# A change to a kernel

A Trainium2 kernel in raw Bass. Each change is traced through the code before it is run; then its result is given, and at the end why.

## The inputs

From the reference program:

~~~python
kernel_name = 'mk_adaln_ffn_d2_seqx_r4_42d1ac'
~~~

The reference program's inputs, by name, type and shape:

~~~text
x: float32 [16, 256, 256]
condB_zX: float32 [16]
condB_zY: float32 [16]
condB_zR: float32 [16]
itok_B_0_8: int32 [16]
L0_ffn_W_fc: float32 [1024, 256]
L0_ffn_b_fc: float32 [1024]
L0_ffn_A_fc: float32 [16, 256]
L0_ffn_B_fc: float32 [1024, 16]
L0_ffn_W_proj: float32 [256, 1024]
L0_ffn_b_proj: float32 [256]
L0_ffn_A_proj: float32 [16, 1024]
L0_ffn_B_proj: float32 [256, 16]
L1_cond_W1: float32 [10, 256, 64]
L1_cond_b1: float32 [10, 64]
L1_cond_W2: float32 [10, 64, 256]
L1_cond_b2: float32 [10, 256]
L1_cond_gamma: float32 [10, 256]
L1_cond_beta: float32 [10, 256]
L1_ffn_W_qkv: float32 [256, 768]
L1_ffn_b_qkv: float32 [768]
L1_ffn_W_gate: float32 [256, 8]
L1_ffn_b_gate: float32 [8]
L1_ffn_W_experts: float32 [8, 256, 256]
L1_ffn_b_experts: float32 [8, 256]
~~~

## The kernel

This version passes the check below. Parts that the changes do not touch are left out, as marked.

~~~python
from contextlib import ExitStack
import concourse.bass as bass
from concourse import mybir
ALU = mybir.AluOpType
ACT = mybir.ActivationFunctionType
AX = mybir.AxisListType
F32 = mybir.dt.float32
F32R = mybir.dt.float32r
BF16 = mybir.dt.bfloat16
I32 = mybir.dt.int32
P = 128
B, S, D = 16, 256, 256
F = 1024
H, HD = 16, 16
E = 8
# ... lines 16 to 18 left out
BT = 2
TOK = BT * S
STEPS = B // BT
NT = TOK // P
DC = D // P
FC = F // P
NH = BT * H
NG = NH // 4
VW = HD + 1
QMAX, QMIN = 127.0, -128.0
MAGIC = 1.5 * 2.0**23
LN_EPS = 1e-5
# ... lines 31 to 57 stand in the diff
    eng.wait_ge(sem, value)
def block_kernel(nc, a, out):
    scr = nc.dram_tensor("qk_parts", (2, 3, D, TOK), BF16, kind="Internal").ap()
    ctx = ExitStack()
    with ctx:
        top = [(nc.sbuf_base + 63) // 64 * 64]
        def sb(name, shape, dt=F32, at=None):
            n = 1
            for s in shape[1:]:
                n *= s
            n = (n * (2 if dt == BF16 else 4) + 63) // 64 * 64
            if at is None:
                at = top[0]
                top[0] += n
            t = nc.alloc_sbuf_tensor_at(name, shape, dt, offset=at)
            return t
# ... lines 74 to 77 left out
        def sem(name):
            return ctx.enter_context(nc.semaphore(name))
        ident = sb("ident", [P, P])
# ... lines 81 to 85 left out
        bex = sb("bex", [64, D], F32R)
        bias_cols = sb("bias_cols", [P, 12])
# ... lines 88 to 95 stand in the diff
        qk_parts = sb("qk_parts_sb", [P, 3, 4, TOK], BF16, at=h_at)
        qk_at = region(2 * H * TOK * 2)
        qs = sb("qs", [P, H, TOK], BF16, at=qk_at)
        ks = sb("ks", [P, H, TOK], BF16, at=qk_at + H * TOK * 2)
        act_h, act_l = sb("act_h", [P, DC, TOK], F32R), sb("act_l", [P, DC, TOK], F32R)
        x = sb("x", [P, NT, D + 2])
        u_at, d_at, t_at = region(4096), region(4096), region(4096)
        up = sb("up", [P, NT, D], at=u_at)
        wraw = sb("wraw", [P, 2, BT, D], at=u_at)
        y = sb("y", [P, NT, D], at=u_at)
        dn = sb("dn", [P, NT, D], at=d_at)
# ... lines 107 to 112 stand in the diff
        acc = sb("acc", [P, NT, D])
# ... lines 114 to 120 stand in the diff
        rden = sb("rden", [P, 2, 4, 1])
        nm = sb("nm", [P, 4, 2])
        bc = sb("bc", [P, BT, 3, D])
        w1_h, w1_l = sb("w1_h", [P, BT, DC, P], F32R), sb("w1_l", [P, BT, DC, P], F32R)
        w2_h, w2_l = sb("w2_h", [P, BT, D], F32R), sb("w2_l", [P, BT, D], F32R)
        b1c = sb("b1c", [P, BT])
        st = sb("st", [P, NT, 6])
        mv = sb("mv", [P, NT, 2])
        ve, rsd, rst = sb("ve", [P, NT]), sb("rsd", [P, NT]), sb("rst", [P, NT])
        lg, ge, gt, g2 = (sb(n, [P, NT, E]) for n in ("lg", "ge", "gt", "g2"))
        eq, s1, s2, cmb = (sb(n, [P, NT, E]) for n in ("eq", "s1", "s2", "cmb"))
# ... lines 132 to 144 left out
        b_fcn = sb("b_fcn", [P, FC, R], at=qk_at + 23616)
        b_pjn = sb("b_pjn", [P, DC, R], at=qk_at + 24128)
        bt_pj = sb("bt_pj", [R, D], at=qk_at + 24256)
        bias_rows = sb("bias_rows", [12, P], at=qk_at + 25600)
        bex_raw = sb("bex_raw", [64, D], at=qk_at + 26112)
# ... lines 150 to 160 stand in the diff
        bex_loaded = sem("bex_loaded")
        bex_zeroed = sem("bex_zeroed")
# ... lines 163 to 171 left out
        v_step = sem("v_step")
        p_step = sem("p_step")
# ... lines 174 to 179 stand in the diff
        h_ready = sem("h_ready")
        x1_ready = sem("x1_ready")
        xb2_ready = sem("xb2_ready")
        lang_loaded = sem("lang_loaded")
        lang_split = sem("lang_split")
# ... lines 185 to 191 stand in the diff
        parts_ready = sem("parts_ready")
        scr_written = sem("scr_written")
        qk_loaded = [sem(f"qk_loaded{b}") for b in range(BT)]
# ... lines 195 to 198 left out
        moe_added = sem("moe_added")
        gen_full = sem("gen_full")
        main_step = sem("main_step")
        att_step = sem("att_step")
        s_ready = sem("s_ready")
# ... lines 204 to 210 stand in the diff
        ot_used = sem("ot_used")
        att_added = sem("att_added")
        stored = sem("stored")
        settled = {n: sem(f"settled_{n}") for n in ("sp", "pool", "pe", "dve")}
        def settle(eng, name):
            eng.sem_inc(settled[name], 1)
        DONE = {}
        for c in range(DC):
            DONE[("CT", c)] = (at_ready, 3 * DC, c)
            DONE[("XT", c)] = (at_ready, 3 * DC, DC + c)
            DONE[("ZT", c)] = (at_ready, 3 * DC, 2 * DC + c)
        for f in range(FC):
            DONE[("FC", f)] = (g_ready, FC, f)
        for t in range(NT):
            DONE[("PJ", t)] = (x1_ready, NT, t)
# ... lines 226 to 234 stand in the diff
            eng.wait_ge(gen_full, k * NU + UNITS.index(unit) + 1)
# ... lines 236 to 243 stand in the diff
            sp.dma_start(wfc_n[:], a["L0_ffn_W_fc"].rearrange("(c p) d -> p c d", p=P)).then_inc(w_loaded, 16)
            sp.dma_start(a_fc[:], a["L0_ffn_A_fc"]).then_inc(lora_loaded, 16)
            sp.dma_start(b_fcn[:], a["L0_ffn_B_fc"].rearrange("(c p) r -> p c r", p=P)).then_inc(lora_loaded, 16)
            sp.dma_start(wpj_n[:], a["L0_ffn_W_proj"].rearrange("(c p) f -> p c f", p=P)).then_inc(w_loaded, 16)
            sp.dma_start(a_pj[:], a["L0_ffn_A_proj"]).then_inc(lora_loaded, 16)
            sp.dma_start(b_pjn[:], a["L0_ffn_B_proj"].rearrange("(c p) r -> p c r", p=P)).then_inc(lora_loaded, 16)
            sp.dma_start(bias_rows[0:8, :], a["L0_ffn_b_fc"].rearrange("(c p) -> c p", p=P)).then_inc(bias_loaded, 16)
            sp.dma_start(bias_rows[8:12, :], a["L1_ffn_b_qkv"][0:2 * D].rearrange("(c p) -> c p", p=P)).then_inc(bias_loaded, 16)
            for dst, src in ((bpj_bc[:], a["L0_ffn_b_proj"]), (bvg_bc[:, 0:D], a["L1_ffn_b_qkv"][2 * D:3 * D]),
                             (bvg_bc[:, D:D + E], a["L1_ffn_b_gate"])):
                sp.dma_start(dst, src.partition_broadcast(P)).then_inc(bias_loaded, 16)
            for i, n in enumerate(("condB_zX", "condB_zY", "condB_zR")):
                sp.dma_start(z_all[:, i, :], a[n].partition_broadcast(P)).then_inc(bias_loaded, 16)
            sp.dma_start(wqkv_n[:], a["L1_ffn_W_qkv"].rearrange("(c p) n -> p c n", p=P)).then_inc(rest_loaded, 16)
            sp.dma_start(wg_n[:], a["L1_ffn_W_gate"].rearrange("(c p) n -> p c n", p=P)).then_inc(rest_loaded, 16)
            for c in range(DC):
                sp.dma_start(wex_n[:, c], a["L1_ffn_W_experts"][:, c * P:(c + 1) * P, :].rearrange("e p f -> p e f"))\
                    .then_inc(rest_loaded, 16)
            sp.wait_ge(bex_zeroed, 1)
# ... lines 263 to 271 stand in the diff
                                         min_val=0, max_val=L - 1)
                    w1 = a["L1_cond_W1"][bass.ds(lang, 1)].rearrange("l (c p) a -> p (l c) a", p=P)
                    w2 = a["L1_cond_W2"][bass.ds(lang, 1)].rearrange("l a h -> (l a) h")
                    b1 = a["L1_cond_b1"][bass.ds(lang, 1)].rearrange("l a -> a l")
                    for half in range(2):
                        sp.dma_start(wraw[:, 0, b].rearrange("p (c m) -> p c m", c=DC)[:, :, half * A:(half + 1) * A], w1)\
                            .then_inc(lang_loaded, 16)
                        sp.dma_start(wraw[half * A:(half + 1) * A, 1, b], w2).then_inc(lang_loaded, 16)
                        with nc.allow_non_contiguous_dma(reason="one bias for each partition"):
                            sp.dma_start(b1c[half * A:(half + 1) * A, b:b + 1], b1).then_inc(lang_loaded, 16)
# ... lines 282 to 298 stand in the diff
                        for c in range(8):
                            sp.dma_start(dst[16 * c:16 * c + 16, :, b * S:(b + 1) * S],
# ... lines 301 to 312 stand in the diff
            nc.gpsimd.memset(ident[:], 0.0).then_inc(p_step, 1)
            nc.gpsimd.memset(bex_raw[:], 0.0).then_inc(bex_zeroed, 1)
            pool.wait_ge(p_step, 1)
            nc.gpsimd.affine_select(out=ident[:], in_=ident[:], compare_op=ALU.not_equal, fill=1.0, base=0,
# ... lines 317 to 319 left out
            nc.gpsimd.memset(val[:], 0.0).then_inc(p_step, 1)
            pool.wait_ge(p_step, 2)
            nc.gpsimd.memset(val[:, :, 0:H * VW].rearrange("p t (h w) -> p t h w", w=VW)[:, :, :, HD:VW], 1.0)
            nc.gpsimd.memset(cs[:].bitcast(F32), 0.0).then_inc(consts_made, 1)
            for i in range(2):
# ... lines 325 to 333 stand in the diff
                def link(ins):
                    n[0] += 1
                    ins.then_inc(p_step, 1)
                    pool.wait_ge(p_step, base + n[0])
                    settle(pool, "pool")
                wait(pool, x1_ready, k * NT)
# ... lines 340 to 344 left out
                wait(pool, at_ready, k * 3 * DC)
                settle(pool, "pool")
                for b in range(BT):
                    t0, t1 = 2 * b, 2 * b + 1
                    pool.dma_start(up[1:P, t0], xs[b, 0:P - 1]).then_inc(x_loaded, 16)
                    pool.dma_start(up[0:1, t0], xs[b, 1:2]).then_inc(x_loaded, 16)
                    pool.dma_start(up[:, t1], xs[b, P - 1:2 * P - 1]).then_inc(x_loaded, 16)
                    pool.dma_start(dn[:, t0], xs[b, 1:P + 1]).then_inc(x_loaded, 16)
                    pool.dma_start(dn[0:P - 1, t1], xs[b, P + 1:2 * P]).then_inc(x_loaded, 16)
                    pool.dma_start(dn[P - 1:P, t1], xs[b, 2 * P - 2:2 * P - 1]).then_inc(x_loaded, 16)
                nc.gpsimd.tensor_copy(z_cur[:], z_all[:, :, bass.ds(k * BT, BT)])
                pool.wait_ge(x_loaded, 16 * 14 * (k + 1))
                settle(pool, "pool")
# ... lines 358 to 392 stand in the diff
                main(k)
        @block.tensor
        def _(pe):
            def mm(o, l, r, start=True, stop=True):
                return pe.matmul(o, l, r, start=start, stop=stop)
# ... lines 398 to 404 left out
            def bank():
                wait(pe, setup_ev, job[0] - 7)
# ... lines 407 to 417 left out
            pe.wait_ge(bias_loaded, 16 * 8)
            o = bank()
            pe.transpose(o[:, 0:12], bias_rows[:], ident[0:12, 0:12]).then_inc(setup_pe, 1)
# ... lines 421 to 440 left out
            for f2 in range(FC // 2):
                o = bank()
                for i in range(2):
                    f = 2 * f2 + i
                    for c in range(DC):
                        ins = pe.transpose(o[:, i * D + c * P:i * D + (c + 1) * P],
                                           tq1[:, c * F + f * P:c * F + (f + 1) * P], ident[:])
                ins.then_inc(setup_pe, 1)
            pe.wait_ge(setup_ev, job[0])
            pe.wait_ge(wts_ready, 1)
# ... lines 451 to 466 stand in the diff
                    else:
                        pe.wait_ge(z_ready, (k + 1) * NT)
                        src = y
                    for t in range(NT):
                        ins = pe.transpose(o[:, t * P:(t + 1) * P], src[:, t, i * P:(i + 1) * P], ident[:])
                elif kind == "FC":
                    pe.wait_ge(at_ready, k * 3 * DC + DC)
# ... lines 474 to 476 left out
                elif kind == "PJ":
                    pe.wait_ge(h_ready, (k + 1) * FC)
# ... lines 479 to 482 left out
                elif kind == "A1":
                    pe.wait_ge(at_ready, k * 3 * DC + 2 * DC)
# ... lines 485 to 490 left out
                elif kind == "A2":
# ... lines 492 to 494 left out
                    ins = mm(o[:, 0:D], rs[:, tok], w2_l[:, i // 2], False, True)
                elif kind == "V":
                    pe.wait_ge(at_ready, (k + 1) * 3 * DC)
                    tok = slice(i * P, (i + 1) * P)
                    for c in range(DC):
                        ins = mm3(o[:, 0:D + E], act_h[:, c, tok], act_l[:, c, tok], wvg_h[:, c], wvg_l[:, c],
                                  c == 0, c == DC - 1)
                elif kind == "QK":
                    w = slice(i * P, (i + 1) * P)
                    for c in range(DC):
                        ins = mm3(o[:], wqk_h[:, c, w], wqk_l[:, c, w], act_h[:, c], act_l[:, c], c == 0, c == DC - 1)
                elif kind == "CB":
                    pe.wait_ge(comb_ready, k + 1)
                    settle(pe, "pe")
                    for t in range(NT):
                        ins = pe.transpose(o[0:64, t * P:(t + 1) * P], cs[:, t].bitcast(F32), ident[:])
# ... lines 511 to 521 left out
            def scores(j, n):
# ... lines 523 to 536 stand in the diff
                                           prob[:, n % 2, qt, kt * P:(kt + 1) * P], ident[:])
                ins.then_inc(pt_full, 1)
# ... lines 539 to 575 stand in the diff
        def _(act):
            def hi(dst, src):
                nc.scalar.activation(dst, src, ACT.Copy).then_inc(hi_ready, 1)
# ... lines 579 to 583 left out
            for c in range(DC):
                for half in range(2):
                    act.wait_ge(setup_pe, 12 + 2 * c + half + 1)
                    hi(wfc_h[:, c, half * 512:(half + 1) * 512], banks[(12 + 2 * c + half) % 8][:])
            for f2 in range(FC // 2):
                act.wait_ge(setup_pe, 16 + f2 + 1)
                hi(wpj_h[:, 2 * f2:2 * f2 + 2], banks[(16 + f2) % 8][:].rearrange("p (f o) -> p f o", f=2))
# ... lines 591 to 597 stand in the diff
                    full(act, k, u)
                    wait(act, h_ready, k * FC + i - 1)
                    signal(nc.scalar.activation(gel[:, i % 2], psum(u)[:], ACT.Gelu, bias=bias_cols[:, i:i + 1]), u)
                elif kind == "A1":
                    full(act, k, u)
                    act.wait_ge(lang_loaded, 16 * 18 * (k + 1))
                    for b in range(BT):
                        tok = slice(b * S, (b + 1) * S)
                        ins = nc.scalar.activation(r1[:, tok], psum(u)[:, tok], ACT.Relu, bias=b1c[:, b:b + 1])
                    signal(ins, u)
# ... lines 608 to 615 stand in the diff
                elif kind == "CB":
                    full(act, k, u)
                    signal(nc.scalar.activation(cbt[:], psum(u)[0:64, :], ACT.Copy), u)
            def exps(j, n):
# ... lines 620 to 642 stand in the diff
        def _(dve):
            n0 = [0]
            def link0(ins):
                n0[0] += 1
                ins.then_inc(v_step, 1)
                dve.wait_ge(v_step, n0[0])
            for half in range(2):
                dve.wait_ge(setup_pe, half + 1)
                nc.vector.tensor_copy(bt_fc[:, half * 512:(half + 1) * 512], banks[half][0:R, :]).then_inc(setup_ev, 1)
            dve.wait_ge(setup_pe, 3)
            nc.vector.tensor_copy(bt_pj[:], banks[2][0:R, 0:D]).then_inc(setup_ev, 1)
            dve.wait_ge(setup_pe, 4)
# ... lines 655 to 660 stand in the diff
                                        apply_absolute_value=True).then_inc(amax_part, 1)
            def quantized(i, w, low_rank):
# ... lines 663 to 673 left out
                for jb in range(4):
                    b = 4 + 4 * i + jb
                    dve.wait_ge(setup_pe, b + 1)
                    dst = (tq2 if i == 0 else tq1)
                    ins = nc.vector.scalar_tensor_tensor(dst[:, jb * 512:(jb + 1) * 512], banks[b % 8][:], 2.0,
# ... lines 679 to 682 left out
            dve.sem_inc(eff_ready, 1)
            quantized(1, wpj_n, 1)
            dve.sem_inc(eff_ready, 1)
# ... lines 686 to 689 left out
            for jb in range(8):
                dve.wait_ge(hi_ready, 4 + jb + 1)
                o = banks[(12 + jb) % 8]
                if jb < 4:
                    c, half = divmod(jb, 2)
                    w = slice(half * 512, (half + 1) * 512)
                    ins = nc.vector.tensor_tensor(wfc_l[:, c, w], o[:], wfc_h[:, c, w].bitcast(F32), ALU.subtract)
                else:
                    f = 2 * (jb - 4)
                    ins = nc.vector.tensor_tensor(wpj_l[:, f:f + 2], o[:].rearrange("p (f o) -> p f o", f=2),
                                                  wpj_h[:, f:f + 2].bitcast(F32), ALU.subtract)
                ins.then_inc(setup_ev, 1)
            nc.vector.tensor_tensor(wex_l[:], wex_n[:], wex_h[:].bitcast(F32), ALU.subtract)
            dve.wait_ge(bex_loaded, 64)
            link0(nc.vector.tensor_copy(bex[:], bex_raw[:]))
            nc.vector.tensor_tensor(bex[32:64], bex_raw[32:64], bex[32:64].bitcast(F32), ALU.subtract)\
# ... lines 706 to 715 stand in the diff
                ins.then_inc(main_step, 1)
# ... lines 717 to 724 stand in the diff
                    dve.wait_ge(g_ready, k * FC + i + 1)
                    link(k, nc.vector.tensor_copy(hid_h[:, i], gel[:, i % 2]))
                    nc.vector.tensor_tensor(hid_l[:, i], gel[:, i % 2], hid_h[:, i].bitcast(F32), ALU.subtract)\
# ... lines 728 to 732 left out
                elif kind == "A1":
                    dve.wait_ge(r1_ready, k + 1)
                    link(k, nc.vector.tensor_copy(rs[:], r1[:]))
                    nc.vector.tensor_tensor(rs[A:P], r1[A:P], rs[A:P].bitcast(F32), ALU.subtract).then_inc(rs_ready, 1)
# ... lines 737 to 744 left out
                elif kind == "V":
                    full(dve, k, u)
                    nc.vector.tensor_tensor(val[:, i, 0:H * VW].rearrange("p (h w) -> p h w", w=VW)[:, :, 0:HD],
                                            o[:, 0:D].rearrange("p (h d) -> p h d", d=HD),
                                            bvg_bc[:, 0:D].rearrange("p (h d) -> p h d", d=HD), ALU.add)
# ... lines 750 to 776 stand in the diff
                return v.unsqueeze(2).to_broadcast([P, NT, E])
            def gate_shift(k):
                dve.wait_ge(v_ready, (k + 1) * NT)
                link(k, nc.vector.tensor_reduce(gm[:], lg[:], AX.X, ALU.max))
                nc.vector.tensor_tensor(lg[:], lg[:], wide(gm[:]), ALU.subtract).then_inc(lg_ready, 1)
            def gate_top2(k):
                dve.wait_ge(ge_ready, k + 1)
                link(k, nc.vector.tensor_reduce(gm[:], ge[:], AX.X, ALU.add))
                link(k, nc.vector.reciprocal(gm[:], gm[:]))
                link(k, nc.vector.tensor_tensor(gt[:], ge[:], wide(gm[:]), ALU.mult))
                for g, s in ((gt, s1), (g2, s2)):
                    link(k, nc.vector.tensor_reduce(gm[:], g[:], AX.X, ALU.max))
                    link(k, nc.vector.tensor_tensor(eq[:], g[:], wide(gm[:]), ALU.is_equal))
                    link(k, nc.vector.tensor_tensor(eq[:], eq[:], rank_row[:].unsqueeze(1).to_broadcast([P, NT, E]),
                                                    ALU.mult))
                    link(k, nc.vector.tensor_reduce(gm[:], eq[:], AX.X, ALU.max))
                    link(k, nc.vector.tensor_tensor(s[:], eq[:], wide(gm[:]), ALU.is_equal))
                    if g is gt:
                        link(k, nc.vector.scalar_tensor_tensor(g2[:], s1[:], -2.0, gt[:], ALU.mult, ALU.add))
                link(k, nc.vector.tensor_tensor(s1[:], s1[:], s2[:], ALU.add))
                link(k, nc.vector.tensor_tensor(cmb[:], s1[:], gt[:], ALU.mult))
                nc.vector.tensor_copy(cs[:, :, 0:E], cmb[:])
                link(k, nc.vector.tensor_copy(cs[:, :, 32:32 + E], cmb[:]))
                nc.vector.tensor_tensor(cs[:, :, E:2 * E], cmb[:], cs[:, :, 0:E].bitcast(F32), ALU.subtract)
                nc.vector.tensor_tensor(cs[:, :, 32 + E:32 + 2 * E], cmb[:], cs[:, :, 0:E].bitcast(F32), ALU.subtract)\
                    .then_inc(comb_ready, 1)
            def split_languages(k):
                dve.wait_ge(lang_loaded, 16 * 18 * (k + 1))
                w1 = wraw[:, 0].rearrange("p b (c m) -> p b c m", c=DC)
                nc.vector.tensor_copy(w1_h[:], w1)
                link(k, nc.vector.tensor_copy(w2_h[:], wraw[:, 1]))
                nc.vector.tensor_tensor(w1_l[:], w1, w1_h[:].bitcast(F32), ALU.subtract)
                nc.vector.tensor_tensor(w2_l[:], wraw[:, 1], w2_h[:].bitcast(F32), ALU.subtract).then_inc(lang_split, 1)
            def normalize(k):
                link(k, nc.vector.tensor_scalar(ve[:], mv[:, :, 1], LN_EPS, None, ALU.add))
                link(k, nc.vector.tensor_scalar(rsd[:].bitcast(I32), ve[:].bitcast(I32), -0.5, RSQRT_SEED,
                                                ALU.mult, ALU.add))
                for _ in range(4):
                    link(k, nc.vector.scalar_tensor_tensor(rst[:], rsd[:], -0.5, rsd[:], ALU.mult, ALU.mult))
# ... lines 816 to 830 stand in the diff
                s[0] += 1
                ins.then_inc(att_step, 1)
                dve.wait_ge(att_step, j * A_STEP + s[0])
# ... lines 834 to 875 stand in the diff
        "L0_ffn_B_fc", "L0_ffn_W_proj", "L0_ffn_b_proj", "L0_ffn_A_proj", "L0_ffn_B_proj", "L1_cond_W1",
# ... lines 877 to 891 left out
~~~

## The check

Each version is built for the chip and then run in the instruction-level simulator with its race detector on. The run must end, and the outputs must be finite and agree with the reference within bounds. A version can fail by a data race, a semaphore race, a deadlock, NaN or inf, wrong values, a read of memory that it has not written, or a refusal by the build. The simulator fills memory that was never written with NaN and refuses most reads of bytes that still belong to an earlier tile.

## Change 1, to the kernel above

~~~diff
--- before.py
+++ after.py
@@ -31,27 +31,40 @@
 RSQRT_SEED = 1597463007.0
 Q_PART = (0, 0, 1, 1, 0, 2, 1, 2)
 K_PART = (0, 1, 0, 1, 2, 0, 2, 1)
-FFN_UNITS = [("CT", c) for c in range(DC)] + [("FC", f) for f in range(FC)]
-MID_UNITS = (
-    [("PJ", t) for t in range(NT)]
+FREE_WORK = [("W", 0), ("ST", 0), ("SPLIT", 0), ("LN", 0)]
+SLOTTED = (
+    [("W", 0), ("ST", 0)]
+    + [("CT", c) for c in range(DC)]
+    + [("FC", f) for f in range(FC)]
+    + [("PJ", t) for t in range(NT)]
     + [("XT", c) for c in range(DC)]
-    + [("A1", 0)]
+    + [("SPLIT", 0), ("A1", 0)]
     + [("A2", t) for t in range(NT)]
+    + [("LN", 0)]
     + [("ZT", c) for c in range(DC)]
+    + [("QK", m) for m in range(4)]
+    + [("V", t) for t in range(NT)]
 )
-END_UNITS = [("V", t) for t in range(NT)] + [("QK", m) for m in range(4)] + [("CB", 0)]
-for _t in range(NT):
-    END_UNITS += [("MB", _t)] + [("ME", 4 * _t + q) for q in range(4)]
-UNITS = FFN_UNITS + MID_UNITS + END_UNITS
+EXPERTS = [("ME", 0), ("ME", 1), ("ME", 2), ("CB", 0), ("ME", 3), ("MB", 0)]
+for _t in range(1, NT):
+    EXPERTS += [("ME", 4 * _t + q) for q in range(4)] + [("MB", _t)]
+UNITS = [u for u in SLOTTED + EXPERTS if u not in FREE_WORK]
 NU = len(UNITS)
-SLOT = {("CT", 0): 1, ("CT", 1): 1, ("PJ", 0): 5, ("PJ", 1): 8, ("PJ", 2): 11, ("PJ", 3): 14,
-        ("XT", 0): 17, ("XT", 1): 17, ("A1", 0): 19, ("A2", 0): 21, ("A2", 1): 21, ("A2", 2): 22,
-        ("A2", 3): 22, ("ZT", 0): 28, ("ZT", 1): 28}
-for _f in range(FC):
-    SLOT[("FC", _f)] = 3
-SPLIT_SLOT = 4
-LN_SLOT = 23
-NSLOT = NH + 3
+FIRST_SLOT = {"W": [0], "ST": [3], "CT": [4, 4], "FC": [6] * 8, "PJ": [8, 10, 12, 14], "XT": [15, 15],
+              "SPLIT": [15], "A1": [17], "A2": [18, 18, 19, 19], "LN": [19], "ZT": [24, 24],
+              "QK": [26, 28, 30, 32], "V": [35, 35, 36, 36]}
+SLOT = {(kind, i): n for kind, at in FIRST_SLOT.items() for i, n in enumerate(at)}
+NSLOT = NH + 5
+BANK = {}
+for _i, _u in enumerate(u for u in UNITS if u not in EXPERTS):
+    BANK[_u] = 6 + _i % 2
+for _i, _u in enumerate(EXPERTS):
+    BANK[_u] = (0, 1, 6, 7)[_i % 4]
+def before(u):
+    at = UNITS.index(u)
+    for i in range(at - 1, at - NU - 1, -1):
+        if BANK[UNITS[i]] == BANK[u]:
+            return UNITS[i], i < 0
 def wait(eng, sem, value):
     if isinstance(value, int) and value <= 0:
         return
@@ -88,8 +101,8 @@
         bpj_bc = sb("bpj_bc", [P, D])
         bvg_bc = sb("bvg_bc", [P, D + E])
         rank_row = sb("rank_row", [P, E])
-        z_all = sb("z_all", [P, 3, B])
-        z_cur = sb("z_cur", [P, 3, BT])
+        z_all = sb("z_all", [P, 4, B])
+        z_cur = sb("z_cur", [P, 4, BT])
         h_at = region(2 * FC * TOK * 4)
         hid_h = sb("hid_h", [P, FC, TOK], F32R, at=h_at)
         hid_l = sb("hid_l", [P, FC, TOK], F32R, at=h_at + FC * TOK * 4)
@@ -107,6 +120,7 @@
         xb2 = sb("xb2", [P, NT, D], at=d_at)
         lap = sb("lap", [P, NT, D], at=t_at)
         gel = sb("gel", [P, 2, TOK], at=t_at)
+        qf = sb("qf", [P, 2, TOK], at=t_at)
         r1 = sb("r1", [P, TOK], at=t_at)
         rs = sb("rs", [P, TOK], F32R, at=t_at + TOK * 4)
         x1 = sb("x1", [P, NT, D])
@@ -114,7 +128,6 @@
         val = sb("val", [P, NT, H * VW + 16])
         p_at, pts_at = region(4096), region(4096)
         prob = sb("prob", [P, 2, 2, S], at=p_at)
-        qf = sb("qf", [P, 2, TOK], at=p_at)
         pts = sb("pts", [P, 2, 2, S], at=pts_at)
         ovs = sb("ovs", [P, S])
         tmp = sb("tmp", [P, 2, 4, HD])
@@ -150,11 +163,11 @@
         bt_fc = sb("bt_fc", [R, F], at=p_at)
         a_pj = sb("a_pj", [R, F], at=pts_at)
         banks = [ctx.enter_context(nc.psum_tensor(f"bank{i}", [P, 512], F32)) for i in range(8)]
-        sc = banks[0:3]
-        pt = banks[3:5]
-        ov = banks[5]
-        gen = banks[6:8]
+        sc = banks[0:2]
+        pt = banks[2:4]
+        ov = banks[4:6]
         w_loaded = sem("w_loaded")
+        z_made = sem("z_made")
         lora_loaded = sem("lora_loaded")
         rest_loaded = sem("rest_loaded")
         bias_loaded = sem("bias_loaded")
@@ -174,6 +187,9 @@
         x_loaded = sem("x_loaded")
         c_ready = sem("c_ready")
         xb_ready = sem("xb_ready")
+        sums_ready = sem("sums_ready")
+        w_ready = sem("w_ready")
+        wx_ready = sem("wx_ready")
         ah_ready = sem("ah_ready")
         at_ready = sem("at_ready")
         g_ready = sem("g_ready")
@@ -185,7 +201,6 @@
         r1_ready = sem("r1_ready")
         rs_ready = sem("rs_ready")
         y_ready = sem("y_ready")
-        zn_ready = sem("zn_ready")
         z_ready = sem("z_ready")
         v_ready = sem("v_ready")
         qf_ready = sem("qf_ready")
@@ -204,7 +219,7 @@
         nm_ready = sem("nm_ready")
         p_ready = sem("p_ready")
         pt_full = sem("pt_full")
-        pts_ready = [sem(f"pts_ready{i}") for i in range(2)]
+        pts_ready = sem("pts_ready")
         pv_done = sem("pv_done")
         ovs_ready = sem("ovs_ready")
         ot_ready = sem("ot_ready")
@@ -226,9 +241,9 @@
             DONE[("A2", t)] = (y_ready, NT, t)
             DONE[("V", t)] = (v_ready, NT, t)
             DONE[("QK", t)] = (qf_ready, 4, t)
-            DONE[("MB", t)] = (moe_added, 5 * NT, 5 * t)
             for q in range(4):
-                DONE[("ME", 4 * t + q)] = (moe_added, 5 * NT, 5 * t + q + 1)
+                DONE[("ME", 4 * t + q)] = (moe_added, 5 * NT, 5 * t + q)
+            DONE[("MB", t)] = (moe_added, 5 * NT, 5 * t + 4)
         DONE[("A1", 0)] = (r1_ready, 1, 0)
         DONE[("CB", 0)] = (combt_ready, 1, 0)
         def full(eng, k, unit):
@@ -236,8 +251,8 @@
         def signal(ins, unit):
             ins.then_inc(DONE[unit][0], 1)
         def psum(unit):
-            return gen[UNITS.index(unit) % 2]
-        P_CREDIT, PT_CREDIT, PV_CREDIT = 3, 2, 2
+            return banks[BANK[unit]]
+        P_CREDIT, PT_CREDIT, PTS_CREDIT, PV_CREDIT, OT_CREDIT = 2, 2, 2, 2, 2
         block = ctx.enter_context(nc.Block())
         @block.sync
         def _(sp):
@@ -263,9 +278,7 @@
             for r in (0, 8, 32, 40):
                 sp.dma_start(bex_raw[r:r + E, :], a["L1_ffn_b_experts"]).then_inc(bex_loaded, 16)
             def languages(k):
-                sp.wait_ge(c_ready, k + 1)
-                settle(sp, "sp")
-                wait(sp, z_ready, k * NT)
+                sp.wait_ge(at_ready, k * 3 * DC + DC)
                 settle(sp, "sp")
                 for b in range(BT):
                     lang = sp.value_load(a["itok_B_0_8"].rearrange("(o n) -> o n", o=1)[:, bass.ds(k * BT + b, 1)],
@@ -282,17 +295,17 @@
                     for i, n in enumerate(("L1_cond_b2", "L1_cond_gamma", "L1_cond_beta")):
                         sp.dma_start(bc[:, b, i], a[n][bass.ds(lang, 1)].rearrange("l h -> (l h)").partition_broadcast(P))\
                             .then_inc(lang_loaded, 16)
-            def stores(j):
-                for b in range(BT):
-                    sp.wait_ge(att_added, j * NG + (b + 1) * NG // BT)
-                    settle(sp, "sp")
-                    sp.dma_start(out[bass.ds(j * BT + b, 1)].rearrange("b (t p) d -> p (b t) d", p=P),
-                                 acc[:, 2 * b:2 * b + 2]).then_inc(stored, 16)
-            def stack(k):
+            def store(j, b):
+                sp.wait_ge(att_added, j * NG + (b + 1) * NG // BT)
+                settle(sp, "sp")
+                sp.dma_start(out[bass.ds(j * BT + b, 1)].rearrange("b (t p) d -> p (b t) d", p=P),
+                             acc[:, 2 * b:2 * b + 2]).then_inc(stored, 16)
+            def write_parts(k):
                 for m in range(4):
                     sp.wait_ge(parts_ready, 4 * k + m + 1)
                     sp.dma_start(scr[m // 2, :, (m % 2) * P:(m % 2 + 1) * P, :].rearrange("s p t -> p s t"),
                                  qk_parts[:, :, m, :]).then_inc(scr_written, 16)
+            def read_parts(k):
                 sp.wait_ge(scr_written, 64 * (k + 1))
                 for b in range(BT):
                     for i, (dst, part) in enumerate(((qs, Q_PART), (ks, K_PART))):
@@ -301,12 +314,16 @@
                                          scr[i, part[c], :, b * S:(b + 1) * S].rearrange("(h d) t -> d h t", d=HD))\
                                 .then_inc(qk_loaded[b], 16)
             languages(0)
-            stack(0)
+            write_parts(0)
+            read_parts(0)
             with sp.Fori(1, STEPS) as k:
                 languages(k)
-                stores(k - 1)
-                stack(k)
-            stores(STEPS - 1)
+                store(k - 1, 0)
+                write_parts(k)
+                store(k - 1, 1)
+                read_parts(k)
+            store(STEPS - 1, 0)
+            store(STEPS - 1, 1)
             sp.wait_ge(stored, 16 * BT * STEPS)
         @block.gpsimd
         def _(pool):
@@ -325,9 +342,9 @@
                 pool.wait_ge(amax_part, i + 1)
                 nc.gpsimd.partition_all_reduce(amax[:, 2 + i:3 + i], amax[:, i:i + 1], P,
                                                bass.bass_isa.ReduceOp.max).then_inc(amax_all, 1)
-            pool.wait_ge(bias_loaded, 16 * 8)
+            pool.wait_ge(z_made, 1)
             xi = x[:, :, 1:D + 1]
-            N_STEP = 14
+            N_STEP = 1
             def main(k):
                 base = 2 + k * N_STEP
                 n = [0]
@@ -358,35 +375,16 @@
                 nc.gpsimd.tensor_copy(x[:, :, 0:1], x[:, :, 2:3])
                 link(nc.gpsimd.tensor_copy(x[:, :, D + 1:D + 2], x[:, :, D - 1:D]))
                 nc.gpsimd.tensor_tensor(dn[:], up[:], dn[:], ALU.add)
-                link(nc.gpsimd.tensor_tensor(lap[:], x[:, :, 0:D], x[:, :, 2:D + 2], ALU.add))
-                link(nc.gpsimd.tensor_scalar(up[:], xi, -2.0, None, ALU.mult))
-                nc.gpsimd.tensor_tensor(dn[:], dn[:], up[:], ALU.add)
-                link(nc.gpsimd.tensor_tensor(lap[:], lap[:], up[:], ALU.add))
-                for b in range(BT):
-                    ts = slice(2 * b, 2 * b + 2)
-                    nc.gpsimd.tensor_scalar(dn[:, ts], dn[:, ts], z_cur[:, 1, b:b + 1], None, ALU.mult)
-                    ins = nc.gpsimd.tensor_scalar(lap[:, ts], lap[:, ts], z_cur[:, 0, b:b + 1], None, ALU.mult)
-                link(ins)
-                link(nc.gpsimd.tensor_tensor(lap[:], lap[:], dn[:], ALU.add))
-                link(nc.gpsimd.tensor_scalar(dn[:], xi, -1.0, 1.0, ALU.mult, ALU.add))
-                link(nc.gpsimd.tensor_tensor(dn[:], dn[:], xi, ALU.mult))
-                for b in range(BT):
-                    ts = slice(2 * b, 2 * b + 2)
-                    ins = nc.gpsimd.tensor_scalar(dn[:, ts], dn[:, ts], z_cur[:, 2, b:b + 1], None, ALU.mult)
-                link(ins)
-                nc.gpsimd.tensor_tensor(dn[:], lap[:], dn[:], ALU.add).then_inc(c_ready, 1)
+                wait(pool, parts_ready, k * 4)
+                nc.gpsimd.tensor_tensor(lap[:], x[:, :, 0:D], x[:, :, 2:D + 2], ALU.add).then_inc(sums_ready, 1)
+                pool.wait_ge(w_ready, k + 1)
+                nc.gpsimd.tensor_tensor(up[:], up[:], xi, ALU.mult).then_inc(wx_ready, 1)
                 nc.gpsimd.tensor_tensor(xi, xi, bpj_bc[:].unsqueeze(1).to_broadcast([P, NT, D]), ALU.add)\
                     .then_inc(xb_ready, 1)
                 pool.wait_ge(lang_loaded, 16 * 18 * (k + 1))
                 for t in range(NT):
                     pool.wait_ge(x1_ready, k * NT + t + 1)
                     nc.gpsimd.tensor_tensor(xb2[:, t], x1[:, t], bc[:, t // 2, 0], ALU.add).then_inc(xb2_ready, 1)
-                for t in range(NT):
-                    pool.wait_ge(zn_ready, k * NT + t + 1)
-                    link(nc.gpsimd.tensor_tensor(y[:, t], y[:, t], bc[:, t // 2, 1], ALU.mult))
-                    nc.gpsimd.tensor_tensor(y[:, t], y[:, t], bc[:, t // 2, 2], ALU.add).then_inc(z_ready, 1)
-                while n[0] < N_STEP:
-                    link(nc.gpsimd.tensor_copy(z_cur[:, 0, 0:1], z_cur[:, 0, 0:1]))
                 assert n[0] == N_STEP, n[0]
             main(0)
             with pool.Fori(1, STEPS) as k:
@@ -451,16 +449,17 @@
             pe.sem_inc(pt_full, PT_CREDIT)
             pe.sem_inc(pv_done, PV_CREDIT)
             def unit(k, u):
+                if u in FREE_WORK:
+                    return
                 kind, i = u
-                at = UNITS.index(u)
-                prev = UNITS[at - 2]
-                s, n, place = DONE[prev]
-                wait(pe, s, (k if at >= 2 else k - 1) * n + place + 1)
+                prev, earlier = before(u)
+                done, n, place = DONE[prev]
+                wait(pe, done, (k - 1 if earlier else k) * n + place + 1)
                 o = psum(u)
                 if kind in ("CT", "XT", "ZT"):
                     if kind == "CT":
                         pe.wait_ge(c_ready, k + 1)
-                        src = dn
+                        src = up
                     elif kind == "XT":
                         pe.wait_ge(x1_ready, (k + 1) * NT)
                         src = x1
@@ -523,14 +522,16 @@
                 b, h = divmod(n, H)
                 if h == 0:
                     pe.wait_ge(qk_loaded[b], 256 * (j + 1))
-                pe.wait_ge(p_ready, j * NH + n + 1 - 3 + P_CREDIT)
+                if n == 0:
+                    pe.wait_ge(moe_added, 5 * NT * (j + 1))
+                pe.wait_ge(p_ready, j * NH + n - 1 + P_CREDIT)
                 for qt in range(2):
                     q0 = b * S + qt * P
-                    ins = mm(sc[n % 3][:, qt * S:(qt + 1) * S], qs[:, h, q0:q0 + P], ks[:, h, b * S:(b + 1) * S])
+                    ins = mm(sc[n % 2][:, qt * S:(qt + 1) * S], qs[:, h, q0:q0 + P], ks[:, h, b * S:(b + 1) * S])
                 ins.then_inc(s_ready, 1)
             def turn(j, n):
                 pe.wait_ge(p_ready, j * NH + n + 1 + P_CREDIT)
-                pe.wait_ge(pts_ready[n % 2], j * NH // 2 + n // 2 + 1)
+                pe.wait_ge(pts_ready, j * NH + n - 1 + PTS_CREDIT)
                 for kt in range(2):
                     for qt in range(2):
                         ins = pe.transpose(pt[n % 2][:, kt * S + qt * P:kt * S + (qt + 1) * P],
@@ -539,37 +540,37 @@
             def values(j, n):
                 b, h = divmod(n, H)
                 g, q = divmod(n, 4)
-                pe.wait_ge(pts_ready[n % 2], j * NH // 2 + n // 2 + 2)
+                pe.wait_ge(pts_ready, j * NH + n + 1 + PTS_CREDIT)
                 if q == 0:
-                    pe.wait_ge(ot_used, j * NG + g + 1)
+                    pe.wait_ge(ot_used, j * NG + g - 1 + OT_CREDIT)
                 for kt in range(2):
-                    ins = mm(ov[32 * q:32 * q + 32, 0:S], val[:, 2 * b + kt, h * VW:h * VW + 32],
+                    ins = mm(ov[g % 2][32 * q:32 * q + 32, 0:S], val[:, 2 * b + kt, h * VW:h * VW + 32],
                              pts[:, n % 2, kt], kt == 0, kt == 1)
                 ins.then_inc(pv_done, 1)
             def turn_back(j, g):
                 pe.wait_ge(ovs_ready, j * NG + g + 1)
                 for qt in range(2):
-                    ins = pe.transpose(ov[:, S + qt * P:S + (qt + 1) * P], ovs[:, qt * P:(qt + 1) * P], ident[:])
+                    ins = pe.transpose(ov[g % 2][:, S + qt * P:S + (qt + 1) * P], ovs[:, qt * P:(qt + 1) * P], ident[:])
                 ins.then_inc(ot_ready, 1)
             def slots(k, j):
                 for n in range(NSLOT):
                     if n < NH:
                         scores(j, n)
+                    if 2 <= n < NH + 2:
+                        turn(j, n - 2)
+                    if 3 <= n < NH + 3:
+                        values(j, n - 3)
+                    if n >= 7 and n % 4 == 3:
+                        turn_back(j, (n - 7) // 4)
                     if k is not None:
-                        for u in FFN_UNITS + MID_UNITS:
+                        for u in SLOTTED:
                             if SLOT[u] == n:
                                 unit(k, u)
-                    if n >= 6 and (n - 3) % 4 == 3:
-                        turn_back(j, (n - 3) // 4)
-                    if 1 <= n <= NH:
-                        turn(j, n - 1)
-                    if 2 <= n <= NH + 1:
-                        values(j, n - 2)
-            for u in UNITS:
+            for u in SLOTTED + EXPERTS:
                 unit(0, u)
             with pe.Fori(1, STEPS) as k:
                 slots(k, k - 1)
-                for u in END_UNITS:
+                for u in EXPERTS:
                     unit(k, u)
             slots(None, STEPS - 1)
         @block.scalar
@@ -591,7 +592,13 @@
             act.sem_inc(p_ready, P_CREDIT)
             def unit(k, u):
                 kind, i = u
-                if kind in ("CT", "XT", "ZT"):
+                if kind == "W":
+                    act.wait_ge(sums_ready, k + 1)
+                    for b in range(BT):
+                        ins = nc.scalar.activation(up[:, 2 * b:2 * b + 2], x[:, 2 * b:2 * b + 2, 1:D + 1], ACT.Identity,
+                                                   scale=z_cur[:, 2, b:b + 1], bias=z_cur[:, 3, b:b + 1])
+                    ins.then_inc(w_ready, 1)
+                elif kind in ("CT", "XT", "ZT"):
                     full(act, k, u)
                     nc.scalar.activation(act_h[:, i], psum(u)[:], ACT.Copy).then_inc(ah_ready, 1)
                 elif kind == "FC":
@@ -608,8 +615,10 @@
                 elif kind == "QK":
                     full(act, k, u)
                     wait(act, parts_ready, 4 * k + i - 1)
-                    signal(nc.scalar.activation(qf[:, i % 2], psum(u)[:], ACT.Identity, bias=bias_cols[:, 8 + i:9 + i],
-                                                scale=0.25 if i < 2 else 1.0), u)
+                    for dst in (qk_parts[:, 0, i], qf[:, i % 2]):
+                        ins = nc.scalar.activation(dst, psum(u)[:], ACT.Identity, bias=bias_cols[:, 8 + i:9 + i],
+                                                   scale=0.25 if i < 2 else 1.0)
+                    signal(ins, u)
                 elif u == ("V", NT - 1):
                     act.wait_ge(lg_ready, k + 1)
                     nc.scalar.activation(ge[:], lg[:], ACT.Exp).then_inc(ge_ready, 1)
@@ -620,23 +629,31 @@
                 act.wait_ge(nm_ready, j * NH + n + 1)
                 act.wait_ge(pt_full, j * NH + n - 1 + PT_CREDIT)
                 for qt in range(2):
-                    ins = nc.scalar.activation(prob[:, n % 2, qt], sc[n % 3][:, qt * S:(qt + 1) * S], ACT.Exp,
+                    ins = nc.scalar.activation(prob[:, n % 2, qt], sc[n % 2][:, qt * S:(qt + 1) * S], ACT.Exp,
                                                bias=nm[:, n % 4, qt:qt + 1])
                 ins.then_inc(p_ready, 1)
+            def copy_turned(j, n):
+                act.wait_ge(pt_full, j * NH + n + 1 + PT_CREDIT)
+                act.wait_ge(pv_done, j * NH + n - 1 + PV_CREDIT)
+                nc.scalar.activation(pts[:, n % 2].rearrange("p a b -> p (a b)"), pt[n % 2][:], ACT.Copy)\
+                    .then_inc(pts_ready, 1)
             def slots(k, j):
                 for n in range(NSLOT):
+                    if 2 <= n < NH + 2:
+                        copy_turned(j, n - 2)
                     if n < NH:
                         exps(j, n)
                     if k is not None:
-                        for u in FFN_UNITS + MID_UNITS:
+                        for u in SLOTTED:
                             if SLOT[u] == n:
                                 unit(k, u)
             act.wait_ge(wts_ready, 1)
-            for u in UNITS:
+            act.sem_inc(pts_ready, PTS_CREDIT)
+            for u in SLOTTED + EXPERTS:
                 unit(0, u)
             with act.Fori(1, STEPS) as k:
                 slots(k, k - 1)
-                for u in END_UNITS:
+                for u in EXPERTS:
                     unit(k, u)
             slots(None, STEPS - 1)
         @block.vector
@@ -655,6 +672,9 @@
             nc.vector.tensor_copy(bias_cols[:], banks[3][:, 0:12]).then_inc(setup_ev, 1)
             dve.wait_ge(setup_ev, 4)
             link0(nc.vector.tensor_scalar(bias_cols[:, 8:10], bias_cols[:, 8:10], 0.25, None, ALU.mult))
+            link0(nc.vector.tensor_tensor(z_all[:, 3], z_all[:, 0], z_all[:, 1], ALU.add))
+            link0(nc.vector.scalar_tensor_tensor(z_all[:, 3], z_all[:, 3], -2.0, z_all[:, 2], ALU.mult, ALU.add))
+            nc.vector.tensor_scalar(z_all[:, 2], z_all[:, 2], -1.0, None, ALU.mult).then_inc(z_made, 1)
             dve.wait_ge(w_loaded, 32)
             for i, w in enumerate((wfc_n, wpj_n)):
                 nc.vector.tensor_reduce(amax[:, i:i + 1], w[:].rearrange("p c d -> p (c d)"), AX.X, ALU.max,
@@ -706,10 +726,8 @@
                 .then_inc(wts_ready, 1)
             dve.wait_ge(wts_ready, 1)
             dve.wait_ge(consts_made, 1)
-            for i in range(2):
-                dve.sem_inc(pts_ready[i], 1)
-            dve.sem_inc(ot_used, 1)
-            M_STEP = 78
+            dve.sem_inc(ot_used, OT_CREDIT)
+            M_STEP = 76
             m = [0]
             def link(k, ins):
                 m[0] += 1
@@ -717,8 +735,22 @@
                 dve.wait_ge(main_step, k * M_STEP + m[0])
             def unit(k, u):
                 kind, i = u
-                o = psum(u)
-                if kind in ("CT", "XT", "ZT"):
+                o = None if u in FREE_WORK else psum(u)
+                if kind == "ST":
+                    dve.wait_ge(wx_ready, k + 1)
+                    for c, src in enumerate((lap, dn)):
+                        for b in range(BT):
+                            ts = slice(2 * b, 2 * b + 2)
+                            ins = nc.vector.scalar_tensor_tensor(up[:, ts], src[:, ts], z_cur[:, c, b:b + 1], up[:, ts],
+                                                                 ALU.mult, ALU.add)
+                        if c == 0:
+                            link(k, ins)
+                    ins.then_inc(c_ready, 1)
+                elif kind == "SPLIT":
+                    split_languages(k)
+                elif kind == "LN":
+                    normalize(k)
+                elif kind in ("CT", "XT", "ZT"):
                     dve.wait_ge(ah_ready, DONE[u][1] * k + DONE[u][2] + 1)
                     signal(nc.vector.tensor_tensor(act_l[:, i], o[:], act_h[:, i].bitcast(F32), ALU.subtract), u)
                 elif kind == "FC":
@@ -750,27 +782,27 @@
                     signal(nc.vector.tensor_tensor(lg[:, i], o[:, D:D + E], bvg_bc[:, D:D + E], ALU.add), u)
                     if i == NT - 1:
                         gate_shift(k)
+                        gate_top2(k)
                 elif kind == "QK":
                     dve.wait_ge(qf_ready, 4 * k + i + 1)
                     q = qf[:, i % 2]
-                    link(k, nc.vector.tensor_copy(qk_parts[:, 0, i], q))
                     link(k, nc.vector.tensor_tensor(q, q, qk_parts[:, 0, i], ALU.subtract))
                     link(k, nc.vector.tensor_copy(qk_parts[:, 1, i], q))
                     nc.vector.tensor_tensor(qk_parts[:, 2, i], q, qk_parts[:, 1, i], ALU.subtract)\
                         .then_inc(parts_ready, 1)
-                    if i == 0:
-                        gate_top2(k)
                 elif kind == "MB":
                     full(dve, k, u)
-                    if i == 0:
-                        wait(dve, stored, 16 * BT * k)
-                    signal(nc.vector.tensor_tensor(acc[:, i], o[:, 0:D], x1[:, i], ALU.add), u)
+                    dve.wait_ge(moe_added, DONE[u][1] * k + DONE[u][2])
+                    signal(nc.vector.tensor_tensor(acc[:, i], o[:, 0:D], acc[:, i], ALU.add), u)
                 elif kind == "ME":
                     full(dve, k, u)
                     t, q = divmod(i, 4)
-                    dve.wait_ge(moe_added, DONE[u][1] * k + DONE[u][2])
-                    link(k, nc.vector.scalar_tensor_tensor(acc[:, t], o[:, 0:D], cmb[:, t, 2 * q:2 * q + 1], acc[:, t],
-                                                           ALU.mult, ALU.add))
+                    if q == 0 and t % 2 == 0:
+                        wait(dve, stored, 16 * (BT * (k - 1) + t // 2 + 1))
+                    if q > 0:
+                        dve.wait_ge(moe_added, DONE[u][1] * k + DONE[u][2])
+                    link(k, nc.vector.scalar_tensor_tensor(acc[:, t], o[:, 0:D], cmb[:, t, 2 * q:2 * q + 1],
+                                                           x1[:, t] if q == 0 else acc[:, t], ALU.mult, ALU.add))
                     signal(nc.vector.scalar_tensor_tensor(acc[:, t], o[:, D:2 * D], cmb[:, t, 2 * q + 1:2 * q + 2],
                                                           acc[:, t], ALU.mult, ALU.add), u)
             def wide(v):
@@ -816,15 +848,15 @@
                     link(k, nc.vector.tensor_tensor(rst[:], rst[:], ve[:], ALU.mult))
                     link(k, nc.vector.scalar_tensor_tensor(rsd[:], rst[:], 1.5, rsd[:], ALU.add, ALU.mult))
                 for t in range(NT):
-                    nc.vector.tensor_scalar(y[:, t], y[:, t], mv[:, t, 0:1], rsd[:, t:t + 1], ALU.subtract, ALU.mult)\
-                        .then_inc(zn_ready, 1)
+                    ins = nc.vector.scalar_tensor_tensor(y[:, t], y[:, t], mv[:, t, 0:1], bc[:, t // 2, 1],
+                                                         ALU.subtract, ALU.mult)
+                link(k, ins)
+                for t in range(NT):
+                    nc.vector.scalar_tensor_tensor(y[:, t], y[:, t], rsd[:, t:t + 1], bc[:, t // 2, 2],
+                                                   ALU.mult, ALU.add).then_inc(z_ready, 1)
             def main_units(k, us):
                 for u in us:
                     unit(k, u)
-                    if u == ("FC", FC - 1):
-                        split_languages(k)
-                    if u == ("A2", NT - 1):
-                        normalize(k)
             A_STEP = NG
             s = [0]
             def alink(j, ins):
@@ -834,42 +866,36 @@
             def slots(k, j):
                 s[0] = 0
                 for n in range(NSLOT):
-                    g = (n - 3) // 4
-                    back = n >= 6 and (n - 3) % 4 == 3
-                    if back:
+                    if n >= 7 and n % 4 == 3:
+                        g = (n - 7) // 4
                         dve.wait_ge(pv_done, j * NH + 4 * g + 4 + PV_CREDIT)
-                        nc.vector.tensor_copy(ovs[:], ov[:, 0:S]).then_inc(ovs_ready, 1)
+                        nc.vector.tensor_copy(ovs[:], ov[g % 2][:, 0:S]).then_inc(ovs_ready, 1)
                     if n < NH:
                         dve.wait_ge(s_ready, j * NH + n + 1)
-                        nc.vector.tensor_reduce(nm[:, n % 4], sc[n % 3][:].rearrange("p (q k) -> p q k", q=2), AX.X,
+                        nc.vector.tensor_reduce(nm[:, n % 4], sc[n % 2][:].rearrange("p (q k) -> p q k", q=2), AX.X,
                                                 ALU.max, negate=True).then_inc(nm_ready, 1)
-                    if k is not None:
-                        main_units(k, [u for u in FFN_UNITS + MID_UNITS if SLOT[u] == n])
-                    if back:
+                    if n >= 8 and n % 4 == 0:
+                        g = (n - 8) // 4
                         b, gb = divmod(g, NG // BT)
                         dve.wait_ge(ot_ready, j * NG + g + 1)
-                        o = ov[:, S:2 * S].rearrange("p (q h w) -> p q h w", q=2, h=4)
+                        o = ov[g % 2][:, S:2 * S].rearrange("p (q h w) -> p q h w", q=2, h=4)
                         alink(j, nc.vector.reciprocal(rden[:], o[:, :, :, HD:VW]))
                         nc.vector.tensor_tensor(tmp[:], o[:, :, :, 0:HD], rden[:].to_broadcast([P, 2, 4, HD]),
                                                 ALU.mult).then_inc(ot_used, 1)
-                        dve.wait_ge(ot_used, j * NG + g + 2)
+                        dve.wait_ge(ot_used, j * NG + g + 1 + OT_CREDIT)
                         dst = acc[:, 2 * b:2 * b + 2, gb * 4 * HD:(gb + 1) * 4 * HD]
                         nc.vector.tensor_tensor(dst, dst, tmp[:].rearrange("p q h w -> p q (h w)"), ALU.add)\
                             .then_inc(att_added, 1)
-                    if 1 <= n <= NH:
-                        i = n - 1
-                        dve.wait_ge(pt_full, j * NH + i + 1 + PT_CREDIT)
-                        dve.wait_ge(pv_done, j * NH + i - 1 + PV_CREDIT)
-                        nc.vector.tensor_copy(pts[:, i % 2].rearrange("p a b -> p (a b)"), pt[i % 2][:])\
-                            .then_inc(pts_ready[i % 2], 1)
+                    if k is not None:
+                        main_units(k, [u for u in SLOTTED if SLOT[u] == n])
             def done():
-                assert m[0] == M_STEP, m[0]
+                assert m[0] == M_STEP, f"{m[0]} steps"
                 m[0] = 0
-            main_units(0, UNITS)
+            main_units(0, SLOTTED + EXPERTS)
             done()
             with dve.Fori(1, STEPS) as k:
                 slots(k, k - 1)
-                main_units(k, END_UNITS)
+                main_units(k, EXPERTS)
                 done()
             slots(None, STEPS - 1)
 _INS = ["x", "condB_zX", "condB_zY", "condB_zR", "itok_B_0_8", "L0_ffn_W_fc", "L0_ffn_b_fc", "L0_ffn_A_fc",
~~~

### Trace

1. The hunks in diff order:
 - Tables: UNITS, SLOT, NSLOT = NH + 5 = 37, BANK and `before()`.
 - `z_all`/`z_cur` get a 4th row. `qf` moves from `p_at` to `t_at`.
 - PSUM: `sc` banks 0-1, `pt` 2-3, `ov` 4-5, units on 6-7, EXPERTS on 0, 1, 6, 7.
 - New semaphores `z_made`, `sums_ready`, `w_ready`, `wx_ready`. `zn_ready` goes, and `pts_ready` becomes one semaphore.
 - DONE places for ME and MB are swapped. Credits change.
 - SP: `languages` waits on `at_ready`. `stores` and `stack` are each split in two and interleaved.
 - Pool: N_STEP 14 to 1. The stencil moves to ACT (W) and DVE (ST), and the LN tail to DVE.
 - PE: `before()` waits, new scores/turn/values order, double `ov`.
 - ACT: W, the first q/k part, `copy_turned`.
 - DVE: `z_all` setup, ST/SPLIT/LN, `gate_top2` moved, ME before MB, new `stored` wait, M_STEP 76.

2. `z_all`: is it loaded before DVE changes it? `bias_loaded` totals 2 + 3 + 3 = 8 DMAs, and PE waits for `16 * 8` before the bias transpose. DVE passes `setup_pe` 4 after that transpose, so the load precedes. Row 3 = R − 2(X + Y) and row 2 = −R; the two row-3 operations are linked. Pool waits `z_made`, which also covers `bpj_bc`.

3. Stencil values: W gives −R·x + R − 2(X+Y), and Pool multiplies by x. ST adds lap·X, then dn·Y. The old expression was the same sum. ACT takes [P,1] scale and bias operands, as the Trainium skill allows (ScalarE). The chain is `sums_ready`, `w_ready`, `wx_ready`, `c_ready`. ST links its first pass before the second reads `up`. CT reads `up`, the result.

4. `t_at` aliases lap, gel, r1, rs, qf. Lap at k waits `parts_ready` 4k, after the last qf read. Gel follows CT, which follows `c_ready`. Qf is written after `full(QK)`, and PE has finished A2's reads of rs by then. Qf half i%2 is reused after `parts_ready` 4k+i−1, which covers i−2. Closed.

5. `qk_parts[:, 0, i]` by ACT aliases hid, which PJ read earlier on PE before QK's `gen_full`. The previous DMA reads end at `scr_written`, then `qk_loaded`, which `scores(j,0)` awaits before FC. QK3 is at slot 32, after scores 31 at slot 31, so `read_parts` cannot overwrite qs/ks early. V at 35 follows values 31 at 34, so val is free.

6. `languages(k)` writes wraw over `up`, plus b1c and bc. `at_ready >= k*6 + 2` means both CT are done. CT(k) follows ZT(k−1), which awaited `z_ready` k·NT, so bc's readers have ended. CT does not need the languages, so no cycle forms.

7. Banks: 31 non-expert units alternate 6, 7; V3 (index 30) has 6, V2 has 7. ME2 on 6 waits V3, and CB on 7 waits V2. ME0 on 0 waits the previous step's MB3 (expert 20, bank 0). Could an exp still read bank 0 or 1? `turn(j,31)` at slot 33 waits exps 31, so no. `scores` at n = 0 waits `moe_added` 20(j+1). DONE places run 0,1,2,3,4 in issue order. At k = 0 the earlier waits are at most zero and skipped.

8. Attention, middle trip n = 10: scores waits exps 8; turn 8 waits copy 6; copy 8 waits values 6; values 7 waits copy 7, issued by ACT in slot 9. The first trips pass on the credits. Turn-back g is at slot 7+4g and its finish at 8+4g; the last are 35 and 36, inside NSLOT 37. `values` of group g waits the finish of g−2, at slot 4g, before slot 4g+3. No cycle.

9. Counts: QK loses 4 links, ST and LN add one each: 78 − 4 + 2 = 76, matching M_STEP. On Pool one printed link remains, N_STEP 1. Lines 340 to 344 are left out; the old printed sum of 13 plus the padding loop does not contradict this. `gate_top2` waits `ge_ready` at slot 36, and ACT's exp needs only `lg_ready`, already issued. LN writes y in linked passes and its last writes give `z_ready`.

10. `acc` and `stored`. Each store is `sp.dma_start(...).then_inc(stored, 16)`, on one semaphore, for b = 0 and b = 1. The old DVE wait was `16 * BT * k`, every increment issued so far. Now `if q == 0 and t % 2 == 0` waits `16 * (BT * (k - 1) + t // 2 + 1)`. At k = 0 the values are −16 and 0, skipped. At k = 1, t = 0 waits 16 and t = 2 waits 32; at k = 4 they are 112 and 128; at k = 7, 208 and 224.

11. Question: does reaching 16 at k = 1 prove that store(0,0) has read `acc[:, 0:2]`? SP runs `store(k - 1, 0)`, `write_parts(k)`, `store(k - 1, 1)`, with no wait on `stored` between them. The second store waits only `att_added` 8 and, through SP order, `parts_ready`. DVE raises `att_added` to 8 in slot 36, before it enters EXPERTS, and `parts_ready` comes from QK units before that. Both DMAs may therefore be in flight when DVE waits for 16.

12. Can another chain order the first? `att_added` and `parts_ready` say nothing about store 0 completing, SP waits `scr_written` only after it has issued the second store, and only the kernel's end waits `stored` elsewhere on SP. The Trainium skill's DMA page says completion is not FIFO per issuing engine, and that two DMAs in flight on one semaphore can fill each other's count, so an intermediate wait may pass early. The odd wait can then be met by the second store's increments. ME0 would overwrite `acc[:, 0]` with store 0's read unordered. The t = 2 wait asks for the total and is sound.

13. The other shared DMA semaphores of the loop whose waits are printed here, `scr_written` 64(k+1), `lang_loaded` 288(k+1), `qk_loaded[b]` 256 and `x_loaded` 224(k+1), are waited on at full totals. The partial `stored` wait is the exception.

14. Weighing: the rest closes. The half-count wait occurs in every Fori trip, first at k = 1, whatever the timing. The time gap between the stores makes wrong data unlikely, so values may agree. The ambiguity of increments is what a race detector would meet first, with the possible `acc` race behind it. The forecast is a semaphore race on `stored`.

Verdict before the run: it fails with a semaphore race (chance of passing: 24 in 100).

### Result

The version failed with a data race.

~~~text
RaceCondition: Single-core race (core 0)
READ(act_h_72) without proper synchronization with prior op WRITE(act_h_72) which is Activation instruction #30, but this READ is only synchronized with Activation instructions through #29.
Prior Instruction I-2657 : ACT Activation wait:S[gen_full]>=23 out=[dt.float32r@act_h_72_set+512:[[1024, 128], [1, 512]]] in=[dt.float32@bank6_set:[[512, 128], [1, 512]], 0, 1, 0] func=ActivationFunctionType.Copy  update:S[ah_ready]++1
Current Instruction I-939 :  PE Matmult out=[dt.float32@bank7_set:[[512, 128], [1, 512]]] in=[dt.float32r@act_h_72_set+512:[[1024, 128], [1, 512]], dt.float32r@wqk_h_54_set+512:[[1024, 128], [1, 128]]] start_tensor_calc=False stop_tensor_calc=False tile_size=(128, 128) tile_position=(0, 0) 
~~~

## Why change 1 failed

Another version passed the same check. Against the failing version:

~~~diff
--- before.py
+++ after.py
@@ -225,7 +225,7 @@
         ot_ready = sem("ot_ready")
         ot_used = sem("ot_used")
         att_added = sem("att_added")
-        stored = sem("stored")
+        stored = [sem(f"stored{b}") for b in range(BT)]
         settled = {n: sem(f"settled_{n}") for n in ("sp", "pool", "pe", "dve")}
         def settle(eng, name):
             eng.sem_inc(settled[name], 1)
@@ -299,7 +299,7 @@
                 sp.wait_ge(att_added, j * NG + (b + 1) * NG // BT)
                 settle(sp, "sp")
                 sp.dma_start(out[bass.ds(j * BT + b, 1)].rearrange("b (t p) d -> p (b t) d", p=P),
-                             acc[:, 2 * b:2 * b + 2]).then_inc(stored, 16)
+                             acc[:, 2 * b:2 * b + 2]).then_inc(stored[b], 16)
             def write_parts(k):
                 for m in range(4):
                     sp.wait_ge(parts_ready, 4 * k + m + 1)
@@ -324,7 +324,8 @@
                 read_parts(k)
             store(STEPS - 1, 0)
             store(STEPS - 1, 1)
-            sp.wait_ge(stored, 16 * BT * STEPS)
+            for b in range(BT):
+                sp.wait_ge(stored[b], 16 * STEPS)
         @block.gpsimd
         def _(pool):
             nc.gpsimd.memset(ident[:], 0.0).then_inc(p_step, 1)
@@ -499,6 +500,7 @@
                         ins = mm3(o[:, 0:D + E], act_h[:, c, tok], act_l[:, c, tok], wvg_h[:, c], wvg_l[:, c],
                                   c == 0, c == DC - 1)
                 elif kind == "QK":
+                    pe.wait_ge(at_ready, (k + 1) * 3 * DC)
                     w = slice(i * P, (i + 1) * P)
                     for c in range(DC):
                         ins = mm3(o[:], wqk_h[:, c, w], wqk_l[:, c, w], act_h[:, c], act_l[:, c], c == 0, c == DC - 1)
@@ -798,7 +800,7 @@
                     full(dve, k, u)
                     t, q = divmod(i, 4)
                     if q == 0 and t % 2 == 0:
-                        wait(dve, stored, 16 * (BT * (k - 1) + t // 2 + 1))
+                        wait(dve, stored[t // 2], 16 * k)
                     if q > 0:
                         dve.wait_ge(moe_added, DONE[u][1] * k + DONE[u][2])
                     link(k, nc.vector.scalar_tensor_tensor(acc[:, t], o[:, 0:D], cmb[:, t, 2 * q:2 * q + 1],
~~~

`SLOTTED` now puts `QK` before `V`. On PE, `V` carries `pe.wait_ge(at_ready, (k + 1) * 3 * DC)`, but `QK` has no such wait. In the original kernel `END_UNITS` began with `V`, so PE's program order gave QK that protection.

In the first step, `unit(0, u)`, which runs no attention between the units and to which the message's `gen_full` count belongs, what remains for QK0 is the wait from `before()`. ZT0, ZT1 and QK0 are units 21, 22 and 23, on banks 7, 6 and 7. QK0 therefore waits for ZT0 only. Its c = 1 matmul reads `act_h[:, 1]`, which ACT copies from ZT1's bank 6.

The message names that pair. I-2657 waits `gen_full` >= 23 (unit 22 plus 1), reads bank6 and writes `act_h` at +512. I-939 reads the same +512 and writes bank7. QK1, on bank 6, would wait for ZT1, too late for QK0.

The deciding rule is from the Trainium skill's architecture page: engines run in parallel and only semaphores order them. A chip could thus read stale `act_h`; the harm depends on timing and was not run. `act_l[:, 1]`, written later by DVE, is likely exposed too.

The repair's `pe.wait_ge(at_ready, (k + 1) * 3 * DC)` in QK waits for all six subtracts, each of which follows its ACT copy. It cures the fault.

The trace in hindsight. No step asked who orders QK's reads of `act_h` and `act_l`. Step 5 examined QK's outputs, and step 7 the banks of the experts and the last V units, so step 14's "the rest closes" is false. Comparing the printed branches `V` (with its `at_ready` wait) and `QK` (none) with the new order in `SLOTTED`, and then evaluating `before(("QK", 0))`, gives ZT0 instead of ZT1.

The `stored` finding of steps 10 to 12 is a different fault. Its arithmetic recounts correctly, and the skill's DMA page warns about two in-flight DMAs sharing a semaphore. The passing version does not have it: it uses `stored[b]` and waits `16 * k`. This run reported the `act_h` race, so it does not show how the checker would have classed the `stored` wait. Step 14's claim that the checker would meet it first failed.

To carry over. When a change reorders units on one engine, list for each moved unit the operands whose ready-wait stood only in a unit that used to precede it. With alternating banks, the bank-reuse wait covers the unit two back and not the one just before.
